# A change to a kernel

A Trainium2 kernel in raw Bass. Each change is traced through the code before it is run; then its result is given, and at the end why.

## The inputs

From the reference program:

~~~python
kernel_name = 'mk_decoder_preln_d2_seqx_r4_464df0'
~~~

The reference program's inputs, by name, type and shape:

~~~text
x: float32 [2, 512, 256]
ctx_1024: float32 [2, 1024, 256]
L0_attn_scale1: float32 [256]
L0_attn_scale2: float32 [256]
L0_attn_gamma: float32 [256]
L0_attn_qkv_w: float32 [768, 256]
L0_attn_proj_w: float32 [256, 256]
L0_attn_proj_b: float32 [256]
L0_attn_conv1_w: float32 [512, 256]
L0_attn_conv1_b: float32 [512]
L0_attn_conv2_w: float32 [256, 512]
L0_attn_conv2_b: float32 [256]
L0_xattn_Wq: float32 [256, 256]
L0_xattn_Wk: float32 [256, 256]
L0_ffn_w_gate: float32 [1024, 256]
L0_ffn_w_up: float32 [1024, 256]
L0_ffn_w_down: float32 [256, 1024]
L1_attn_q_w: float32 [256, 256]
L1_attn_q_b: float32 [256]
L1_attn_k_w: float32 [256, 256]
L1_attn_k_b: float32 [256]
L1_attn_v_w: float32 [256, 256]
L1_attn_v_b: float32 [256]
L1_attn_o_w: float32 [256, 256]
L1_attn_o_b: float32 [256]
L1_xattn_Wq: float32 [256, 256]
L1_xattn_bq: float32 [256]
L1_xattn_Wk: float32 [256, 256]
L1_xattn_bk: float32 [256]
L1_xattn_Wv: float32 [256, 256]
L1_xattn_bv: float32 [256]
L1_xattn_Wo: float32 [256, 256]
L1_xattn_bo: float32 [256]
L1_ffn_base_W: float32 [256, 256]
L1_ffn_base_b: float32 [256]
L1_ffn_disc_mu: float32 [8, 256]
L1_ffn_disc_sigma: float32 [8, 256]
L1_ffn_down_W: float32 [8, 256, 64]
L1_ffn_down_b: float32 [8, 64]
L1_ffn_up_W: float32 [8, 64, 256]
L1_ffn_up_b: float32 [8, 256]
L1_ffn_conv_W: float32 [8, 256, 256]
L1_ffn_conv_b: float32 [8, 256]
~~~

## The kernel

This version passes the check below. Parts that the changes do not touch are left out, as marked.

~~~python
from contextlib import ExitStack
import numpy as np
import concourse.bass as bass
from concourse import mybir
P = 128
B, S, D = 2, 512, 256
SC = 1024
H, DH = 16, 16
T = B * S // P
TB = S // P
CT = B * SC // P
CTB = SC // P
# ... lines 13 to 16 left out
INNER = 1024
KC = INNER // P
# ... lines 19 to 41 left out
ROUND = 12582912.0
MARK = -3.0e38
MASKED = -1.0e30
def decoder(nc, t):
    with ExitStack() as ctx:
# ... lines 47 to 49 left out
        def sem(name):
            if name not in sems:
                sems[name] = ctx.enter_context(nc.semaphore(name))
            return sems[name]
# ... lines 54 to 79 left out
        wq_gate = sb("wq_gate", [P, C, INNER], BF16)
        wq_up = sb("wq_up", [P, C, INNER], BF16)
# ... lines 82 to 90 left out
        w_abs = sb("w_abs", [P, 3])
        gate_out = sb("gate_out", [P, TB])
        bq_dram = nc.dram_tensor("bq_dram", [3, B * H * DH, S], BF16, kind="Internal").ap()
        bk_dram = nc.dram_tensor("bk_dram", [3, B * H * DH, SC], BF16, kind="Internal").ap()
        dq_dram = nc.dram_tensor("dq_dram", [3, B * H * DH, S], BF16, kind="Internal").ap()
        dk_dram = nc.dram_tensor("dk_dram", [3, B * H * DH, S], BF16, kind="Internal").ap()
        WORK = 18560
        work = sb("work", [P, WORK])
        class Area:
            def __init__(self):
                self.at = 0
            def take(self, *shape, dt=F32):
                n = int(np.prod(shape))
                words = n if dt != BF16 else (n + 1) // 2
                ap = work[:, self.at:self.at + words]
                self.at += words
                assert self.at <= WORK, self.at
                if dt != F32:
                    ap = ap.bitcast(dt)
                if len(shape) > 1:
                    lab = "abcd"[:len(shape)]
                    ap = ap.rearrange(f"p ({' '.join(lab)}) -> p {' '.join(lab)}",
                                      **{k: v for k, v in zip(lab, shape)})
                return ap
        a = Area()
        a_qT = a.take(C, T * P)
        a_k = a.take(T, D)
        a_v = a.take(T, C, P + 1)
        a_kv = a.take(B, C, KV)
        a_den = a.take(2, C, HC)
        a_z = a.take(C, HC)
        a_x1 = a.take(T, D)
        a_tmp = a.take(2, D)
        a_hT = a.take(MC, T * P)
        w_raw = [vB[:, 0:C * INNER], vB[:, C * INNER:2 * C * INNER], a.take(C * INNER)]
        spread, at = {}, 0
        for n, k in (("lkv_b", 2 * D), ("av_b", D), ("ao_b", D), ("lo_b", D), ("base_b", D)):
            spread[n] = xin[:].rearrange("p t d -> p (t d)")[:, at:at + k]
            at += k
        b = Area()
        b_q = b.take(2, S, dt=BF16)
        b_k = b.take(2, SC, dt=BF16)
        b_x = b.take(8, SC)
        b_z = b.take(4, SC)
        b_sgn = b.take(2, SC, dt=BF16)
        b_m = b.take(2, SC, dt=BF16)
        b_part = (b_z.rearrange("p a n -> p (a n)")[:, 0:6 * 512].bitcast(BF16)
                  .rearrange("p (g a n) -> p g a n", g=4, a=3))
        b_rest = b_z[:, 3, :].rearrange("p (g n) -> p g n", g=2)
        b_pT = yT
        b_o = y[:].rearrange("p t d -> p (t d)")
        b_cand = b.take(2, NBLK * 8)
        b_top8 = b.take(2, 8)
        b_m8 = b.take(2, 8)
        b_f8 = b.take(2, 8)
        b_g8 = b.take(2, 8)
        b_neg = b.take(2)
        b_te = b.take(2)
        b_cnt = b.take(2, 2)
        b_least = b.take(2)
        b_bad = b.take(2)
        b_all = b.take(4, 2)
        b_den = b.take(2)
        b_r = b.take(2)
        g_s, g_w, g_e = b_x[:, 0:2], b_x[:, 2:4], b_x[:, 4:6]
        g_max = b.take(2, NTOP, 8)
        g_neg = b.take(2, 1)
        g_all = b.take(2, 1)
        g_top = b.take(2, 1)
        g_den = b.take(2, 1)
        g_r = b.take(2, 1)
        c = Area()
        c_am = c.take(T)
        c_am1 = c.take(T)
        c_s = c.take(T)
        c_si = c.take(T)
        c_ag = c.take(T)
        c_au = c.take(T)
        c_q = c.take(2, D)
        c_qb = c.take(2, D, dt=BF16)
# ... lines 171 to 177 stand in the diff
        c_hm1 = c.take(T)
        c_hs = c.take(T)
        c_hi = c.take(T)
        c_ad = c.take(T)
        d = Area()
        d_q = d.take(2, S, dt=BF16)
        d_k = d.take(2, S, dt=BF16)
        d_s = d.take(2, TB, S)
        d_p = d.take(2, TB, S)
        d_pT = d.take(TB, S)
        d_vh = d.take(2, TB * V1)
        d_oT = d.take(2, S)
        d_v = d.take(B * H * TB * V1)
        d_o = d.take(B * H * TB * DH)
        d_val, d_rest = d_s[:, 0, 0:2], d_s[:, 1, 0:2]
        d_part = (d_p.rearrange("p a q n -> p (a q n)")[:, 0:6 * 512].bitcast(BF16)
                  .rearrange("p (g a n) -> p g a n", g=4, a=3))
        d_max = d.take(2, TB)
        d_neg = d.take(2, TB)
        d_r = d.take(2, TB)
        e = Area()
        e_kv2 = e.take(CT, 2 * D)
        e_t = e.take(2, 2 * D)
        e_kk = e.take(2, D)
        e_qT = e.take(C, T * P)
        e_qq = e.take(C, T * P)
        e_kv = e.take(B, C, P)
        e_kn = e.take(B * C)
        e_kr = e.take(B * C)
        e_qn = e.take(2, C, HC)
        e_qr = e.take(2, C, HC)
        f = Area()
        f_mu = f.take(C, E)
        f_sig = f.take(C, E)
        f_s2 = f.take(C, E)
        f_iv = f.take(C, E)
        f_mi = f.take(C, E)
        f_mm = f.take(C, E)
        f_m2i = f.take(C, E)
        f_bn = f.take(C, B, 6)
        f_mv = f.take(C, B, 2)
        f_m1s = f.take(C, B)
        f_m2 = f.take(C, B)
        f_sq = f.take(C, B)
        f_nl = f.take(E)
        f_best = f.take(8)
        f_idx = f.take(8, dt=U32)
        f_down = f.take(B, C, R)
        f_up = f.take(B, D)
        f_conv = f.take(B, C, D)
        f_db = f.take(B)
        f_ub = f.take(B, C)
        f_cb = f.take(B, D)
        f_hT = f.take(T * P)
        f_aT = f.take(C, T * P)
        root_out = sb("root_out", [P, 1])
        b_flagf = sb("b_flagf", [P, 1])
        b_flag = sb("b_flag", [P, 1], I32)
        below = sb("below", [P, 8])
        def wait(eng, name, value):
            if not (isinstance(value, int) and value <= 0):
                eng.wait_ge(sem(name), value)
        def back(i, j, n):
            if n <= j:
                return i, j - n
            if isinstance(i, int) and i == 0:
                return None
            return i - 1, j - n + 4
        block = ctx.enter_context(nc.Block())
        k_units = [(False, cc, bb, bb * SC + lo) for cc in range(C) for bb in range(B) for lo in range(0, SC, S)]
        q_units = [(True, cc, bb, bb * S) for cc in range(C) for bb in range(B)]
        B_UNITS = k_units[:4] + q_units + k_units[4:]
        B_HEAD0 = 8
        @block.sync
        def _(sp):
            sp.dma_start(x[:], t["x"]).then_inc(sem("x_loaded"), 16)
            for n, ap in (("ident", ident), ("blockmask", blockmask), ("headmask", headmask),
                          ("causal", causal), ("below", below)):
                sp.dma_start(ap[:], t[n]).then_inc(sem("const_loaded"), 16)
            for n in ("scale1", "scale2", "conv1_b", "aq_b", "ak_b", "lq_b"):
# ... lines 258 to 360 left out
        def _(pe):
# ... lines 362 to 549 left out
            def gate_up(tt):
                for n, (dst, wq) in enumerate(((wide[0], wq_gate), (wide[1], wq_up))):
                    if tt >= 1:
                        pe.wait_ge(sem(("c_g", "c_h")[n]), tt)
# ... lines 554 to 560 left out
            for tt in range(T):
                if tt + 1 < T:
                    gate_up(tt + 1)
                pe.wait_ge(sem("c_hq"), tt + 1)
                if tt >= 2:
                    pe.wait_ge(sem("c_hT"), tt - 1)
                for kt in range(KC):
                    last = nc.tensor.transpose(half(2, tt % 2).bitcast(BF16)[:, kt * P:(kt + 1) * P],
                                               c_hb[:, tt % 2, kt * P:(kt + 1) * P], ident_bf[:])
# ... lines 570 to 735 left out
        def _(act):
# ... lines 737 to 889 left out
            for tt in range(T):
                act.wait_ge(sem("c_g_ps"), tt + 1)
                if tt >= 2:
                    act.wait_ge(sem("c_h"), tt - 1)
# ... lines 894 to 942 left out
            for tt in range(CT + 1):
                if tt < CT:
                    act.wait_ge(sem("e_kmin"), tt + 1)
                    if tt >= 2:
                        act.wait_ge(sem("e_kv"), tt - 1)
                    nc.scalar.activation(e_t[:, tt % 2, D:2 * D], e_t[:, tt % 2, 0:D], ACT.Exp).then_inc(sem("e_kexp"), 1)
                u = tt - 1
                if u >= 0:
                    act.wait_ge(sem("e_kv"), u + 1)
                    if u >= 2:
                        act.wait_ge(sem("e_kk_summed"), u - 1)
                    nc.scalar.activation(e_kk[:, u % 2, :], e_kv2[:, u, 0:D], ACT.Square).then_inc(sem("e_kk"), 1)
            act.wait_ge(sem("e_kk_summed"), CT)
            for cc in range(C):
                nc.scalar.activation(e_kn[:, cc * B:(cc + 1) * B], half(2, cc)[:, 0:B], ACT.Sqrt,
                                     scale=float(S)).then_inc(sem("e_kn"), 1)
            copy_T(6)
            for g in range(C * B + 1):
                if g < C * B:
                    cc, bb = g // B, g % B
                    act.wait_ge(sem("e_qmin"), g + 1)
                    nc.scalar.activation(e_qq[:, cc, bb * S:(bb + 1) * S], sq[:, g % 2, :], ACT.Exp).then_inc(sem("e_qexp"), 1)
                if g == 0:
                    continue
                cc, bb = (g - 1) // B, (g - 1) % B
                act.wait_ge(sem("e_qelu"), g)
                nc.scalar.activation(e_qq[:, cc, bb * S:(bb + 1) * S], e_qT[:, cc, bb * S:(bb + 1) * S],
                                     ACT.Square).then_inc(sem("e_qT"), 1)
            for tt in range(T):
                act.wait_ge(sem("e_at_ps"), tt + 1)
                if tt >= 2:
                    act.wait_ge(sem("y_ready"), 7 * T + tt - 1)
                nc.scalar.activation(e_qn[:, tt % 2], half(1, tt % 2)[:, D:D + H].rearrange("p (c h) -> p c h", c=C),
                                     ACT.Sqrt, scale=float(DH)).then_inc(sem("e_qn"), 1)
            copy_T(7)
            load_roots()
            roots(6)
            copy_T(8)
            for bb in range(B):
                act.wait_ge(sem("f_h_ps"), bb + 1)
                nc.scalar.activation(f_hT[0:R, bb * S:(bb + 1) * S], half(1, bb)[0:R, :], ACT.Relu,
                                     bias=f_db[0:R, bb:bb + 1]).then_inc(sem("f_hT"), 1)
            for g in range(C * B):
                bb, cc = g // C, g % C
                act.wait_ge(sem("f_a_ps"), g + 1)
                nc.scalar.activation(f_aT[:, cc, bb * S:(bb + 1) * S], half(2, g % 2), ACT.Identity,
                                     bias=f_ub[:, bb, cc:cc + 1]).then_inc(sem("f_aT"), 1)
        @block.gpsimd
        def _(pool):
            pool.wait_ge(sem("w_mean"), 1)
            for n in range(3):
                nc.gpsimd.tensor_scalar(w_raw[n], w_raw[n], w_scale[:, n:n + 1], 1.0, ALU.mult, ALU.mult).then_inc(sem("pool_step"), 1)
                pool.wait_ge(sem("pool_step"), 2 * n + 1)
                nc.gpsimd.tensor_scalar(w_raw[n], w_raw[n], ROUND, 1.0, ALU.add, ALU.mult).then_inc(sem("pool_step"), 1)
                pool.wait_ge(sem("pool_step"), 2 * n + 2)
                nc.gpsimd.tensor_scalar(w_raw[n], w_raw[n], -ROUND, 1.0, ALU.add, ALU.mult).then_inc(sem("w_whole"), 1)
            def b_below(i, j):
                for k in range(2):
                    n = (2 * j + k) % 4
                    wait(pool, "b_tr", i * 16 + 2 * (2 * j + k - 3))
                    pool.wait_ge(sem("b_mask"), i * 8 + (2 * j + k + 1))
                    nc.gpsimd.tensor_tensor(b_z[:, n, :], b_x[:, 2 * j + k, :], b_m[:, k, :], ALU.mult).then_inc(sem("b_z"), 1)
            def b_chosen(i, j):
                for k in range(2):
                    n = (2 * j + k) % 4
                    pool.wait_ge(sem("b_final"), i * 8 + (2 * j + k + 1))
                    nc.gpsimd.tensor_tensor(b_z[:, n, :], b_x[:, 2 * j + k, :], b_z[:, n, :], ALU.subtract).then_inc(sem("b_weights"), 1)
            def b_slot(i, j, now=True):
                old = back(i, j, 2)
                if old:
                    b_chosen(*old)
                if now:
                    b_below(i, j)
            for n in range(4):
                pool.wait_ge(sem(f"b_stored{n}"), 16 * len(B_UNITS) // 4)
            for j in range(4):
                b_slot(0, j)
            with pool.Fori(1, PAIRS // 4) as i:
                for j in range(4):
                    b_slot(i, j)
# ... lines 1023 to 1032 stand in the diff
            steps = [0]
            def link(ins):
                steps[0] += 1
                ins.then_inc(sem("dve_step"), 1)
                dve.wait_ge(sem("dve_step"), steps[0])
            def gate(k=0):
                nc.vector.tensor_copy(gate_out[:, k:k + 1], w_abs[:, 0:1])
            def stats(tt):
                return nc.vector.bn_stats(bn[:, tt, :], x[:, tt, :])
            def ln_variance(first):
                for tt in range(first, T):
                    ins = stats(tt)
                link(ins)
                for tt in range(T):
                    ins = nc.vector.bn_aggr(mv[:, tt, :], bn[:, tt, :])
                link(ins)
                nc.vector.tensor_scalar(var[:], mv[:, :, 1], LN_EPS, None, ALU.add).then_inc(sem("ln_var"), 1)
            def ln_inverse(n):
                dve.wait_ge(sem("ln_sd"), n)
                link(nc.vector.reciprocal(rstd[:], sd[:]))
            def ln_tile(tt, dst, done):
                nc.vector.tensor_scalar(dst[:, tt, :], x[:, tt, :], mv[:, tt, 0:1], rstd[:, tt:tt + 1],
                                        ALU.subtract, ALU.mult).then_inc(sem(done), 1)
            def layer_norm(n, dst, done, first=0):
                ln_variance(first)
                ln_inverse(n)
                for tt in range(T):
                    ln_tile(tt, dst, done)
            def rms_scale(src, n):
                dve.wait_ge(sem("a_norm"), n)
                link(nc.vector.reciprocal(rstd[:], sd[:]))
                link(nc.vector.tensor_scalar(rstd[:], rstd[:], RMS_GAIN, None, ALU.mult))
                for tt in range(T):
                    nc.vector.tensor_scalar(y[:, tt, :], src[:, tt, :], rstd[:, tt:tt + 1], None,
                                            ALU.mult).then_inc(sem("y_ready"), 1)
            nc.vector.memset(ones[:], 1.0).then_inc(sem("ones_set"), 1)
            nc.vector.memset(a_v[:, :, :, P:P + 1], 1.0).then_inc(sem("a_vones"), 1)
            dve.wait_ge(sem("x_loaded"), 16)
            layer_norm(1, xin, "a_ln")
            rms_scale(xin, 1)
            dve.wait_ge(sem("const_loaded"), 16 * 14)
            nc.vector.tensor_scalar(negident[:], ident[:], -1.0, None, ALU.mult)
            nc.vector.tensor_copy(ident_bf[:], ident[:])
            for n in ("proj_b", "conv2_b"):
                ins = nc.vector.tensor_tensor(rows[n][:], rows[n][:], gamma[:], ALU.mult)
            link(ins)
            nc.vector.tensor_tensor(xin[:], xin[:], rows["proj_b"][:].unsqueeze(1).broadcast_to([P, T, D]), ALU.add)
            link(nc.vector.tensor_tensor(x[:], x[:], rows["conv2_b"][:].unsqueeze(1).broadcast_to([P, T, D]), ALU.add))
            dve.wait_ge(sem("w_raw_loaded"), 48)
            for n in range(3):
                ins = nc.vector.tensor_reduce(w_abs[:, n:n + 1], w_raw[n], AX.X, ALU.add, apply_absolute_value=True)
            ins.then_inc(sem("w_abs"), 1)
            for bb in range(B):
                dve.wait_ge(sem("a_kvsum_ps"), bb + 1)
                for cc in range(C):
                    ps = half(2, bb)[:, cc * KV:(cc + 1) * KV]
                    nc.vector.tensor_tensor(a_kv[:, bb, cc, 0:P], ps[:, 0:P], blockmask[:], ALU.mult)
                    ins = nc.vector.tensor_scalar(a_kv[:, bb, cc, P:KV], headmask[:], ps[:, P:P + 1], None, ALU.mult)
                ins.then_inc(sem("a_kvsum"), 1)
            dve.wait_ge(sem("w_abs_ps"), 1)
            link(nc.vector.tensor_scalar(w_mean[:], half(0, 0)[:, 0:3], 1.0 / (D * INNER), 1e-5, ALU.mult, ALU.max))
            nc.vector.reciprocal(w_scale[:], w_mean[:]).then_inc(sem("w_mean"), 1)
            for tt in range(T):
                dve.wait_ge(sem("a_at_ps"), tt + 1)
                ps = bank[tt % 2][:, 0:C * KV].rearrange("p (c k) -> p c k", c=C)
                link(nc.vector.tensor_scalar(a_den[:, tt % 2], ps[:, :, P:KV], 1e-6, None, ALU.add))
                link(nc.vector.reciprocal(a_z, a_den[:, tt % 2]))
                for cc in range(C):
                    ins = nc.vector.tensor_tensor(y[:, tt, cc * P:(cc + 1) * P].rearrange("p (h e) -> p h e", h=HC),
                                            ps[:, cc, 0:P].rearrange("p (h e) -> p h e", h=HC),
                                            a_z[:, cc, :].unsqueeze(2).broadcast_to([P, HC, DH]),
                                            ALU.mult)
                ins.then_inc(sem("y_ready"), 1)
            for tt in range(T):
                dve.wait_ge(sem("a_proj_ps"), tt + 1)
                link(nc.vector.tensor_tensor(a_tmp[:, tt % 2, :], half(0, tt % 2)[:, 0:D], gamma[:], ALU.mult))
                nc.vector.tensor_tensor(a_x1[:, tt, :], a_tmp[:, tt % 2, :], xin[:, tt, :], ALU.add).then_inc(sem("a_x1"), 1)
            rms_scale(a_x1, 2)
            link(nc.vector.tensor_tensor(x[:], x[:], a_x1[:], ALU.add))
            for n, wq in enumerate((wq_gate, wq_up, wq_down)):
# ... lines 1113 to 1115 left out
            for tt in range(T):
                dve.wait_ge(sem("a_mlp_ps"), tt + 1)
                link(nc.vector.tensor_tensor(a_tmp[:, tt % 2, :], half(2, tt % 2)[:, 0:D], gamma[:], ALU.mult))
                ins = nc.vector.tensor_tensor(x[:, tt, :], x[:, tt, :], a_tmp[:, tt % 2, :], ALU.add)
# ... lines 1120 to 1171 left out
            def b_slot(i, j, now=True):
# ... lines 1173 to 1186 left out
                if four:
                    ps = bank[j4 % 2][:, 0:2 * V1].rearrange("p (k v) -> p k v", k=2)
                    den = stepped(nc.vector.scalar_tensor_tensor(out=b_den, in0=b_all[:, j4, :], scalar=1e-9, in1=ps[:, :, DH],
                                                                 op0=ALU.mult, op1=ALU.add))
# ... lines 1191 to 1231 left out
            link(nc.vector.tensor_reduce(b_flagf[:], bank[0][:, 0:2], AX.X, ALU.add))
            nc.vector.tensor_copy(b_flag[:], b_flagf[:]).then_inc(sem("b_flag"), 1)
            dve.wait_ge(sem("b_flag"), 1)
            with dve.If(dve.value_load(b_flag[0:1, 0:1], min_val=0, max_val=2 * P) > 0):
                DS = 2 * NTOP + 2
                with dve.Fori(0, B * H // 2) as i:
                    def chain(ins, k):
                        ins.then_inc(sem("g_step"), 1)
                        dve.wait_ge(sem("g_step"), k)
                    def top(j):
                        s, z, m8 = g_s[:, j % 2, :], b_z[:, j % 2, :], g_max[:, j % 2]
                        dve.wait_ge(sem("g_s_copied"), i * 8 + (j + 1))
                        gate()
                        dve.sem_clear(sem("g_step"))
                        chain(nc.vector.max(m8[:, 0, :], s), 1)
                        nc.vector.tensor_scalar(g_neg[:, j % 2, :], m8[:, 0, 0:1], -1.0, None,
                                                ALU.mult).then_inc(sem("g_neg"), 1)
                        chain(nc.vector.match_replace(z, m8[:, 0, :], s, MARK), 2)
                        for r in range(1, NTOP):
                            chain(nc.vector.max(m8[:, r, :], z), 2 * r + 1)
                            ins = nc.vector.match_replace(z, m8[:, r, :], z, MARK)
                            chain(ins, 2 * r + 2)
                    def probs(j):
                        dve.wait_ge(sem("g_exp"), i * 8 + (j + 1))
                        if j >= 2:
                            dve.wait_ge(sem("g_p_tr"), i * 8 + (j - 1))
                        nc.vector.scalar_tensor_tensor(out=g_w[:, j % 2, :], in0=b_z[:, j % 2, :], scalar=MARK,
                                                       in1=g_e[:, j % 2, :], op0=ALU.is_equal, op1=ALU.mult,
                                                       accum_out=g_top[:, j % 2, :]).then_inc(sem("g_probs"), 1)
                        dve.wait_ge(sem("g_probs"), i * 8 + (j + 1))
                        chain(nc.vector.scalar_tensor_tensor(out=g_den[:, j % 2, :], in0=g_all[:, j % 2, :], scalar=1e-9,
                                                             in1=g_top[:, j % 2, :], op0=ALU.mult, op1=ALU.add), DS - 1)
                        chain(nc.vector.reciprocal(g_r[:, j % 2, :], g_den[:, j % 2, :]), DS)
                    def out(j):
                        dve.wait_ge(sem("g_o_ps"), i * 8 + (j + 1))
                        nc.vector.tensor_scalar(b_o[:, bass.ds((i * 8 + j) * DH, DH)], bank[0][:, 0:DH],
                                                g_r[:, j % 2, :], None, ALU.mult).then_inc(sem("g_o"), 1)
                    for j in range(2 * TB):
                        top(j)
                        probs(j)
                        if j >= 1:
                            out(j - 1)
                    out(2 * TB - 1)
                dve.wait_ge(sem("g_o"), B * H * TB)
            o4 = b_o.rearrange("p (b h q e) -> p b h q e", b=B, h=H, q=TB)
            for tt in range(T):
                xv = x[:, tt, :].rearrange("p (h e) -> p h e", h=H)
                nc.vector.tensor_tensor(xv, xv, o4[:, tt // TB, :, tt % TB, :], ALU.add).then_inc(sem("b_added"), 1)
            dve.wait_ge(sem("b_added"), T)
            layer_norm(3, y, "c_y")
            dve.wait_ge(sem("c_y"), T)
            def absmax(dst, src):
                return nc.vector.tensor_reduce(dst, src, AX.X, ALU.max, apply_absolute_value=True)
            link(absmax(c_am, y[:]))
            link(nc.vector.tensor_scalar(c_am1, c_am, 1e-5, None, ALU.max))
            link(nc.vector.reciprocal(c_s, c_am1))
            link(nc.vector.tensor_scalar(c_s, c_s, 127.0, None, ALU.mult))
            link(nc.vector.tensor_scalar(c_si, c_am1, 1.0 / 127.0, None, ALU.mult))
            nc.vector.tensor_scalar(c_ag, c_si, w_mean[:, 0:1], None, ALU.mult)
            link(nc.vector.tensor_scalar(c_au, c_si, w_mean[:, 1:2], None, ALU.mult))
            def xq_T(tt):
                dve.wait_ge(sem("c_xq_tr"), tt + 1)
                nc.vector.tensor_scalar(c_qT[:, :, tt * P:(tt + 1) * P],
                                        bank[tt % 2][:, 0:P].bitcast(BF16).rearrange("p (c n) -> p c n", c=C),
                                        127.0, -128.0, ALU.min, ALU.max).then_inc(sem("c_xqT"), 1)
            for tt in range(T):
                link(nc.vector.tensor_scalar(c_q[:, tt % 2, :], y[:, tt, :], c_s[:, tt:tt + 1], ROUND, ALU.mult, ALU.add))
                if tt >= 2:
                    dve.wait_ge(sem("c_xq_tr"), tt - 1)
                nc.vector.tensor_scalar(c_qb[:, tt % 2, :], c_q[:, tt % 2, :], ROUND, None, ALU.subtract).then_inc(sem("c_xq"), 1)
                if tt >= 1:
                    xq_T(tt - 1)
            xq_T(T - 1)
            def c_turned(tt):
                dve.wait_ge(sem("c_h_tr"), tt + 1)
                nc.vector.tensor_scalar(c_hT[:, tt % 2], half(2, tt % 2).bitcast(BF16).rearrange("p (k n) -> p k n", k=KC),
                                        127.0, -128.0, ALU.min, ALU.max).then_inc(sem("c_hT"), 1)
            def c_add(tt):
                dve.wait_ge(sem("c_d_ps"), tt + 1)
                dve.wait_ge(sem("c_ad"), tt + 1)
                nc.vector.scalar_tensor_tensor(out=x[:, tt, :], in0=bank[tt % 2][:, 0:D], scalar=c_ad[:, tt:tt + 1],
                                               in1=x[:, tt, :], op0=ALU.mult, op1=ALU.add).then_inc(sem("c_added"), 1)
# ... lines 1314 to 1333 stand in the diff
            c_add(T - 1)
            dve.wait_ge(sem("c_added"), T)
            def bias_to_x(name, normed):
                dve.wait_ge(sem("y_ready"), normed)
                for tt in range(T):
                    ins = nc.vector.tensor_tensor(x[:, tt, :], x[:, tt, :], spread[name], ALU.add)
                link(ins)
            layer_norm(4, y, "y_ready")
            dve.wait_ge(sem("spread_loaded"), 16 * len(spread))
            bias_to_x("ao_b", 5 * T)
            for m in range(C * B * 2 + 2):
                if m < C * B * 2:
                    dve.wait_ge(sem("d_qk_ps"), m + 1)
                    bias = cols[("aq_b", "ak_b")[m % 2]][:, m // (2 * B):m // (2 * B) + 1]
                    if m >= 2:
                        dve.wait_ge(sem("d_rest"), m - 1)
                    nc.vector.tensor_scalar(d_val[:, m % 2, :], half(0, m % 2), bias, (DH ** -0.5, 1.0)[m % 2],
                                            ALU.add, ALU.mult).then_inc(sem("d_val"), 1)
                if 1 <= m <= C * B * 2:
                    dve.wait_ge(sem("d_part1"), m)
                    if m >= 3:
                        dve.wait_ge(sem("d_part3"), m - 2)
                    nc.vector.tensor_tensor(d_rest[:, (m - 1) % 2, :], d_val[:, (m - 1) % 2, :], d_part[:, (m - 1) % 4, 0, :],
                                            ALU.subtract).then_inc(sem("d_rest"), 1)
                if m >= 2:
                    dve.wait_ge(sem("d_part2"), m - 1)
                    nc.vector.tensor_tensor(d_part[:, (m - 2) % 4, 2, :], d_rest[:, m % 2, :], d_part[:, (m - 2) % 4, 1, :],
                                            ALU.subtract).then_inc(sem("d_part3"), 1)
            v4 = d_v.rearrange("p (b h q e) -> p b h q e", b=B, h=H, q=TB)
            nc.vector.memset(d_v.rearrange("p (n e) -> p n e", e=V1)[:, :, DH:V1], 1.0).then_inc(sem("d_vones"), 1)
            for tt in range(T):
                dve.wait_ge(sem("d_v_ps"), tt + 1)
                nc.vector.tensor_tensor(v4[:, tt // TB, :, tt % TB, 0:DH],
                                        half(1, tt % 2)[:, 0:D].rearrange("p (h e) -> p h e", h=H),
                                        spread["av_b"].rearrange("p (h e) -> p h e", h=H), ALU.add).then_inc(sem("d_v"), 1)
            def d_row_max(i, j):
                for qt in range(TB):
                    n = (qt + 1) * P
                    dve.wait_ge(sem("d_scores"), i * 8 + (TB * j + qt + 1))
                    wait(dve, "d_p", i * 8 + (TB * (j - 2) + qt + 1))
                    gate(qt)
                    nc.vector.tensor_tensor_reduce(out=d_s[:, j % 2, qt, 0:n], in0=half(qt // 2, qt % 2)[:, 0:n],
                                                   in1=causal[:, S - n:S], scale=1.0, scalar=MARK, op0=ALU.add,
                                                   op1=ALU.max, accum_out=d_max[:, j % 2, qt:qt + 1]).then_inc(sem("d_s"), 1)
                dve.wait_ge(sem("d_s"), i * 8 + (TB * j + TB))
                nc.vector.tensor_scalar(d_neg[:, j % 2, :], d_max[:, j % 2, :], -1.0, None, ALU.mult).then_inc(sem("d_neg"), 1)
                wait(dve, "d_oT_ps", i * 2 + (j - 1))
                nc.vector.tensor_copy(d_vh[:, j % 2, :], d_v[:, bass.ds((i * 2 + j) * (TB * V1), TB * V1)]).then_inc(sem("d_vh"), 1)
            def d_output(i, j):
                dve.wait_ge(sem("d_o_ps"), i * 2 + (j + 1))
                ps = bank[1][:, 0:TB * V1].rearrange("p (q v) -> p q v", q=TB)
                nc.vector.reciprocal(d_r[:, j % 2, :], ps[:, :, DH]).then_inc(sem("d_r"), 1)
                dve.wait_ge(sem("d_r"), i * 2 + (j + 1))
                nc.vector.tensor_tensor(d_o[:, bass.ds((i * 2 + j) * (TB * DH), TB * DH)].rearrange("p (q e) -> p q e", q=TB),
                                        ps[:, :, 0:DH], d_r[:, j % 2, :].unsqueeze(2).broadcast_to([P, TB, DH]),
                                        ALU.mult).then_inc(sem("d_o"), 1)
            def d_slots(i, first=False, last=False):
                for j in range(2):
                    if not (last and j == 1):
                        d_row_max(i, j + 1)
                    if not (first and j == 0):
                        if j == 0:
                            d_output(i - 1, 1)
                        else:
                            d_output(i, 0)
            d_row_max(0, 0)
            d_slots(0, first=True)
            with dve.Fori(1, B * H // 2 - 1) as i:
                d_slots(i)
            d_slots(B * H // 2 - 1, last=True)
            d_output(B * H // 2 - 1, 1)
            dve.wait_ge(sem("d_o"), B * H)
            o5 = d_o.rearrange("p (b h q e) -> p b h q e", b=B, h=H, q=TB)
            for tt in range(T):
                nc.vector.tensor_copy(y[:, tt, :].rearrange("p (h e) -> p h e", h=H),
                                      o5[:, tt // TB, :, tt % TB, :]).then_inc(sem("y_ready"), 1)
            def add_to_x(ready, banks, done, so_far=0):
                for tt in range(T):
                    dve.wait_ge(sem(ready), so_far + tt + 1)
                    nc.vector.tensor_tensor(x[:, tt, :], banks(tt % 2)[:, 0:D], x[:, tt, :], ALU.add).then_inc(sem(done), 1)
# ... lines 1414 to 1419 left out
            for tt in range(CT + 1):
# ... lines 1421 to 1426 left out
                if tt < CT:
                    dve.wait_ge(sem("e_kv_ps"), tt + 1)
                    nc.vector.tensor_tensor(e_kv2[:, tt, :], half(0, tt % 2), spread["lkv_b"], ALU.add).then_inc(sem("e_biased"), 1)
# ... lines 1430 to 1434 left out
                if u >= 0:
                    dve.wait_ge(sem("e_kexp"), u + 1)
                    nc.vector.scalar_tensor_tensor(out=e_kv2[:, u, 0:D], in0=e_t[:, u % 2, D:2 * D], scalar=-1.0,
                                                   in1=e_kv2[:, u, 0:D], op0=ALU.add, op1=ALU.max).then_inc(sem("e_kv"), 1)
# ... lines 1439 to 1448 left out
            def e_qelu(g):
                cc, sl = g // B, slice(g % B * S, (g % B + 1) * S)
                dve.wait_ge(sem("e_qexp"), g + 1)
                nc.vector.scalar_tensor_tensor(out=e_qT[:, cc, sl], in0=e_qq[:, cc, sl], scalar=-1.0,
                                               in1=e_qT[:, cc, sl], op0=ALU.add, op1=ALU.max).then_inc(sem("e_qelu"), 1)
            for g in range(C * B):
# ... lines 1455 to 1457 left out
                link(nc.vector.tensor_scalar(e_qT[:, cc, sl], q_ps, bias, None, ALU.add))
# ... lines 1459 to 1490 left out
            nc.vector.tensor_tensor(f_m2, f_sq, f_mv[:, :, :, 1], ALU.add).then_inc(sem("f_moments"), 1)
# ... lines 1492 to 1498 left out
            for tt in range(T):
                ins = nc.vector.tensor_tensor(x[:, tt, :], x[:, tt, :], f_cb[:, tt // TB, :], ALU.add)
# ... lines 1501 to 1572 left out
~~~

## The check

Each version is built for the chip and then run in the instruction-level simulator with its race detector on. The run must end, and the outputs must be finite and agree with the reference within bounds. A version can fail by a data race, a semaphore race, a deadlock, NaN or inf, wrong values, a read of memory that it has not written, or a refusal by the build. The simulator fills memory that was never written with NaN and refuses most reads of bytes that still belong to an earlier tile. The race detector takes semaphore waits and drains, with what follows from them, as order. Queue order serves between TensorE's matmuls and transposes, except in the row-tile case below; on another engine it does not order a compute instruction's write after an earlier compute instruction's read, whatever the distance. It also counts as data races, when nothing orders them, two engines on one PSUM bank and 32-partition quadrant, reads included; two matmuls from different row tiles of one tiling mode into one bank and quadrant; and two Pool instructions in which different Q7 cores both read or both write the same 16 partitions, the cores being counted from each operand's start partition. A wait on an engine's compute instruction covers its earlier compute instructions. Most reads of SBUF or PSUM bytes last written under another tensor's name are refused, padding included.

## Change 1, to the kernel above

~~~diff
--- before.py
+++ after.py
@@ -171,7 +171,7 @@
         c_qT = c.take(C, T * P, dt=BF16)
         c_g = c.take(2, INNER)
         c_h = c.take(2, INNER)
-        c_hr = c.take(2, INNER)
+        c_hr = c.take(INNER)
         c_hb = c.take(2, INNER, dt=BF16)
         c_hT = c.take(2, KC, P, dt=BF16)
         c_hm = c.take(T)
@@ -1023,10 +1023,15 @@
             for j in range(2):
                 b_slot(PAIRS // 4, j, now=False)
             for tt in range(T):
-                pool.wait_ge(sem("c_hr"), tt + 1)
+                if tt >= 1:
+                    pool.wait_ge(sem("c_hq"), tt)
+                pool.wait_ge(sem("c_hi"), tt + 1)
+                nc.gpsimd.tensor_scalar(c_hr, c_h[:, tt % 2, :], c_hi[:, tt:tt + 1], ROUND, ALU.mult,
+                                        ALU.add).then_inc(sem("pool_step"), 1)
+                pool.wait_ge(sem("pool_step"), 2 * 3 + tt + 1)
                 if tt >= 2:
                     pool.wait_ge(sem("c_h_tr"), tt - 1)
-                nc.gpsimd.tensor_scalar(c_hb[:, tt % 2, :], c_hr[:, tt % 2, :], -ROUND, 1.0, ALU.add,
+                nc.gpsimd.tensor_scalar(c_hb[:, tt % 2, :], c_hr, -ROUND, 1.0, ALU.add,
                                         ALU.mult).then_inc(sem("c_hq"), 1)
         @block.vector
         def _(dve):
@@ -1314,20 +1319,18 @@
             for tt in range(T):
                 dve.wait_ge(sem("c_g"), tt + 1)
                 dve.wait_ge(sem("c_u_ps"), tt + 1)
+                if tt >= 2:
+                    dve.wait_ge(sem("c_hq"), tt - 1)
                 nc.vector.scalar_tensor_tensor(out=c_h[:, tt % 2, :], in0=wide[1][:], scalar=c_au[:, tt:tt + 1],
                                                in1=c_g[:, tt % 2, :], op0=ALU.mult, op1=ALU.mult).then_inc(sem("c_h"), 1)
-                if tt >= 1:
-                    c_turned(tt - 1)
                 dve.wait_ge(sem("c_h"), tt + 1)
                 link(absmax(c_hm[:, tt:tt + 1], c_h[:, tt % 2, :]))
                 link(nc.vector.tensor_scalar(c_hm1[:, tt:tt + 1], c_hm[:, tt:tt + 1], 1e-5, None, ALU.max))
                 link(nc.vector.reciprocal(c_hs[:, tt:tt + 1], c_hm1[:, tt:tt + 1]))
-                link(nc.vector.tensor_scalar(c_hi[:, tt:tt + 1], c_hs[:, tt:tt + 1], 127.0, None, ALU.mult))
+                nc.vector.tensor_scalar(c_hi[:, tt:tt + 1], c_hs[:, tt:tt + 1], 127.0, None, ALU.mult).then_inc(sem("c_hi"), 1)
+                if tt >= 1:
+                    c_turned(tt - 1)
                 nc.vector.tensor_scalar(c_ad[:, tt:tt + 1], c_hm1[:, tt:tt + 1], w_mean[:, 2:3], 1.0 / 127.0, ALU.mult, ALU.mult).then_inc(sem("c_ad"), 1)
-                if tt >= 2:
-                    dve.wait_ge(sem("c_hq"), tt - 1)
-                nc.vector.tensor_scalar(c_hr[:, tt % 2, :], c_h[:, tt % 2, :], c_hi[:, tt:tt + 1], ROUND,
-                                        ALU.mult, ALU.add).then_inc(sem("c_hr"), 1)
                 if tt >= 1:
                     c_add(tt - 1)
             c_turned(T - 1)
~~~

### Trace

1. The diff, hunk by hunk.
- Hunk 1: `c_hr` shrinks from `c.take(2, INNER)` to `c.take(INNER)`, so `c_hb`, `c_hT`, `c_hm` and the later small `c_` tiles move down 1024 words in `work`.
- Hunk 2: Pool waits on `c_hq` and `c_hi`, computes `c_hr` from `c_h` and `c_hi`, signals `pool_step`, waits for it, then writes `c_hb` from the single `c_hr`.
- Hunk 3: Vector waits `c_hq >= tt - 1` before writing `c_h`. `c_hi` leaves `link` and increments semaphore `c_hi`. `c_turned(tt - 1)` moves after it, and the `c_hr` instruction and semaphore go.

2. Layout. T = 8, C = 2. Six `c_` vectors take 48 words, `c_q` ends at 560, `c_qb` at 816, `c_qT` at 1840, `c_g` at 3888, `c_h` at 5936. Now `c_hr` is 5936..6960, `c_hb` 6960..7984 and `c_hT` 7984..9008, with the small tiles from 9008. The area gets smaller, so space is no concern.

3. Do the moved tiles hit live bytes of the earlier stage? `b_q` takes 512 words and `b_k` 1024, so `b_x` covers 1536..9728. New `c_hb` lies on `b_x[4..6]`-range bytes, partly `g_e` (5632..7680). Vector has waited on `g_exp` and `g_o`, and on all of the attention output, before `layer_norm(3, y, "c_y")`. Pool writes `c_hr` only after `c_hi`, which Vector raises later still. Pool's own old reads of `b_x` are also behind: they feed `b_weights`, and the weights feed the output that Vector adds. The full consumer chain of `b_weights` is in left-out lines, but Pool already wrote `c_hb` over `b_x` bytes 7984..9008 with the same kind of dependence. The closing order here is the Vector work on `b_o` between the two stages, as far as printed.

4. Do they hit the next stage? `d_q` and `d_k` end at 1024, `d_s` at 5120, `d_p` at 9216. New `c_hb` and `c_hT` are under `d_p`, and `c_hi` at 9032 is too. Vector waits `c_added >= T` and then computes the fourth layer norm that the d matmuls need. Each `c_add` waits on `c_d_ps`, which needs `c_hT`, then `c_h_tr`, then `c_hq`. Thus Pool reads of `c_hr` and `c_hi` and TensorE reads of `c_hb` end first. DMA writes into `work` in unprinted sync lines cannot be judged.

5. `pool_step` values. The weight loop raises it twice per n for n = 0, 1, 2: waits 1, 2, 3, 4, 5, 6, total 6. The third instruction of each trip raises `w_whole`. The new wait is `2 * 3 + tt + 1`: tt = 0 gives 7, tt = 3 gives 10, tt = 7 gives 14. One increment per trip, each waited for at once, so the counts are exact. `b_below` and `b_chosen` raise other names.

6. Does Pool read finished operands? `pool.wait_ge(sem("c_hi"), tt + 1)` meets the increment attached to the `c_hi` write of column tt. The `c_h` write is earlier on Vector and was waited for there by `dve.wait_ge(sem("c_h"), tt + 1)`. Both operands have landed. The second Pool instruction reads `c_hr` behind the `pool_step` wait, so no stale read between Pool instructions remains.

7. Is one `c_hr` enough? Trip 0 writes freely. Trip 1 waits `c_hq >= 1`, trip 4 waits 4, trip 7 waits 7: each time the previous reader of `c_hr` has completed. Closed by `pool.wait_ge(sem("c_hq"), tt)`.

8. `c_h` slot reuse. Vector writes slot tt % 2; the previous holder is tile tt-2. Pool now reads it. At tt = 2 the wait is `c_hq >= 1`, meaning tile 0's `c_hb` is written and hence its `c_hr` read of `c_h` is over; at tt = 7 it is 6, tile 5. Vector's own `absmax` read is linked. ScalarE's reuse of `c_g` still follows `c_h` at `tt - 1`, which is unchanged.

9. `c_hb` slot reuse. Pool waits `c_h_tr >= tt - 1` for tt >= 2, so the transposes of tile tt-2 have read it. That line stayed, ahead of the write.

10. Did removing `link` on `c_hi` lose an order? The only Vector reader was the deleted `c_hr` instruction. `c_ad` reads `c_hm1`, which is linked and followed by a wait. `steps[0]` counts only link calls, so `dve_step` stays consistent. Columns of `c_hi` are distinct per tile, so Vector writing column tt+1 while Pool reads tt is harmless.

11. Deadlock question. Vector at trip tt: `c_h(tt)`, `c_hi(tt)`, `c_turned(tt-1)`, `c_add(tt-1)`. At tt = 1, `c_turned(0)` needs `c_h_tr >= 1`. TensorE first runs `gate_up(1)`, needing `c_g >= 1` and `c_h >= 1`, both given by trip 0, then `c_hq >= 1`, which Pool gives from `c_hi(0)`. Transposes follow. If the down matmul of tile 0 sat behind the transposes of tile 1, it would need `c_hq >= 2`; that follows from `c_hi(1)`, which precedes `c_add(0)`. Placing `c_hi` before the wait therefore keeps this open in either arrangement.

12. Later trips. At tt = 4 Vector's early wait is `c_hq >= 3`, tile 2. Pool needs `c_hi >= 3` (trip 2) and `c_h_tr >= 1`, both past. TensorE for tile 2 waits `c_hT >= 1`. At the end `c_turned(7)` needs `c_hq >= 8` from `c_hi(7)`. No cycle appears.

13. `c_hT` and PSUM. `c_turned(tt-1)` overwrites the slot of tile tt-3, whose matmul was waited for by `c_add(tt-3)`. TensorE overwrites `half(2, tt % 2)` only after `c_hT >= tt - 1`. Moving `c_turned` later keeps its waits, so bank order holds.

14. Legality and values. All operands of the new Pool instruction are SBUF fp32; the Trainium skill's PSUM page bars only PSUM operands there. The pointer scalar matches the form used with `w_scale`. The fused mult then add of ROUND gives values near 12582912 ± 127, as on Vector; GPSIMD's ordinary elementwise path computes in fp32, as the skill's GPSIMD page says. The earlier Pool code splits multiply and add, so fused rounding is a small doubt, affecting at most ties.

15. Weighing. No fault is found. The riskiest new access is Pool's read of `c_h[:, tt % 2, :]` against Vector's next write of that slot, closed by `dve.wait_ge(sem("c_hq"), tt - 1)`. What remains is any left-out wait on the deleted semaphore `c_hr`, which no printed line shows. The forecast is a pass.

Verdict before the run: it passes the check (chance of passing: 88 in 100).

### Result

The version passed the check.

## Why change 1 passed

A near version failed with a data race:

~~~text
RaceCondition: Single-core race (core 0)
WRITE(work) without proper synchronization with prior op READ(work) which is Pool instruction #272, but this WRITE is only synchronized with Pool instructions through #271.
Prior Instruction I-4504 :  PL TensorScalarPtr wait:S[pool_step]>=7 out=[dt.bfloat16@work_set+13920:[[37120, 128], [1, 1024]]] in=[dt.float32@work_set+5936:[[18560, 128], [1, 1024]], -12582912, 1] op0=AluOpType.add reverse0=False op1=AluOpType.mult reverse1=False apply_transpose=False is_tensor_scalar_addr=False is_scalar_tensor_tensor=False is_tensor_tensor_scan=False negate_second_output=False  update:S[c_hq]++1
[cut]
~~~

From that version to this one:

~~~diff
--- before.py
+++ after.py
@@ -1024,4 +1024,6 @@
                 b_slot(PAIRS // 4, j, now=False)
             for tt in range(T):
+                if tt >= 1:
+                    pool.wait_ge(sem("c_hq"), tt)
                 pool.wait_ge(sem("c_hi"), tt + 1)
                 nc.gpsimd.tensor_scalar(c_hr, c_h[:, tt % 2, :], c_hi[:, tt:tt + 1], ROUND, ALU.mult,
~~~

The easiest place to break is `c_hr`, cut from two slots to one. Trip tt reads it into `c_hb`, and trip tt+1 rewrites it. `pool.wait_ge(sem("c_hq"), tt)` orders the rewrite: `c_hq` is raised by the reading instruction itself.

The near version lacks only `if tt >= 1:` and that wait. Its message names the earlier read: input `work_set+5936`, which is `c_hr`, output bf16 offset 13920 (word 6960, slot 0 of `c_hb`), waiting `pool_step` >= 7, so tt = 0. The write is not named. It is likely the `c_hr` write of tt = 1, synchronized only through #271, likely the tt = 0 `c_hr` write that the `pool_step` wait covers.

No other line helps. `c_hi` >= 2 comes from Vector's trip 1, before any Vector wait tied to `c_hq`. In later trips Vector's `c_hq` >= tt - 1 reaches only tile tt-2, while the rewrite needs tile tt-1. The deciding rule is the check's: off TensorE, queue order does not put a write after an earlier read.

On a chip. No chip run of this version is shown, and a pass in the simulator leaves that open.

The trace in hindsight. The forecast was right. Step 7 decided it: it names the single-slot hazard and closes it with the `c_hq` wait, whose values 1, 4 and 7 recount correctly. The near run bears it out.

Step 3 is false in one number: it puts new `c_hb` on "`b_x[4..6]`-range bytes". Words 6960..7984 lie on `b_x` indices 5 and 6 only. The overlap with `g_e` (5632..7680) stands.

Step 15 calls the `c_h` reuse the riskiest access. It is real and closed, but step 7's is the one with a failing neighbour.

Steps 3, 4 and 11 rested partly on left-out lines. The pass settles, for the simulator, their order and cycle doubts, step 14's rounding doubt, and step 15's doubt about a leftover wait on `c_hr`.

To carry over. When a double-buffered scratch tile on Pool becomes single, check that a wait or an explicit drain orders each rewrite after the previous trip's reader. A wait on the previous write, or on another engine's wait that lags a tile, does not cover that read.
